# Phase-two output stores: completion semaphore split per output buffer, with its waits recounted and a debug print removed

A Trainium2 kernel in raw Bass, reviewed for correctness before it was run.

## The reference

~~~python
import numpy as np
import jax
import jax.numpy as jnp
def _softmax(x, axis=-1):
    return jax.nn.softmax(x, axis=axis)
def _gelu(x):
    return jax.nn.gelu(x, approximate=True)
def _silu(x):
    return jax.nn.silu(x)
def _sigmoid(x):
    return jax.nn.sigmoid(x)
def _layernorm(x, axis=-1, eps=1e-05):
    m = jnp.mean(x, axis=axis, keepdims=True)
    v = jnp.var(x, axis=axis, keepdims=True)
    return (x - m) / jnp.sqrt(v + eps)
def _scatter_add(tgt, idx, src, axis=0):
    return tgt.at[idx].add(src)
def _segment_sum(src, seg, n):
    return jax.ops.segment_sum(src, seg, n)
kernel_name = 'mk_adaln_d1_jaxref_r4_1d2b17'
def setup_inputs(seed: int=0):
    np.random.seed(seed)
    _w = jnp.asarray
    def _L0_attn_setup():
        import jax, jax.numpy as jnp
        import numpy as np
        HIDDEN = 1024
        HEAD_DIM = 128
        N_Q_HEADS = 32
        N_KV_HEADS = 8
        SLIDING_WINDOW = 256
        ROPE_THETA = 10000.0
        BATCH, SEQ = (1, 512)
        def _rope(t, pos):
            d = t.shape[-1]
            half = d // 2
            inv_freq = ROPE_THETA ** (-jnp.arange(half, dtype=jnp.float32) / half)
            ang = pos[:, None].astype(jnp.float32) * inv_freq[None, :]
            cos = jnp.cos(ang)[None, :, None, :]
            sin = jnp.sin(ang)[None, :, None, :]
            t1, t2 = (t[..., :half], t[..., half:])
            return jnp.concatenate([t1 * cos - t2 * sin, t1 * sin + t2 * cos], axis=-1)
        key = jax.random.key(seed)
        ks = jax.random.split(key, 5)
        w_scale = HIDDEN ** (-0.5)
        return {'x': jax.random.normal(ks[0], (BATCH, SEQ, HIDDEN), jnp.float32), 'wq': jax.random.normal(ks[1], (HIDDEN, N_Q_HEADS * HEAD_DIM), jnp.float32) * w_scale, 'wk': jax.random.normal(ks[2], (HIDDEN, N_KV_HEADS * HEAD_DIM), jnp.float32) * w_scale, 'wv': jax.random.normal(ks[3], (HIDDEN, N_KV_HEADS * HEAD_DIM), jnp.float32) * w_scale, 'wo': jax.random.normal(ks[4], (N_Q_HEADS * HEAD_DIM, HIDDEN), jnp.float32) * w_scale}
    _L0_attn_in = _L0_attn_setup()
    def _L0_ffn_setup():
        import jax, jax.numpy as jnp
        import numpy as np
        N_EXPERTS = 8
        TOP_K = 2
        D_MODEL = 1024
        RANK = 64
        key = jax.random.key(seed)
        k0, k1, k2, k3 = jax.random.split(key, 4)
        inputs = jax.random.normal(k0, (4, 512, D_MODEL), dtype=jnp.float32)
        gate_w = jax.random.normal(k1, (N_EXPERTS, D_MODEL), dtype=jnp.float32) * 0.02
        lora_A = jax.random.normal(k2, (N_EXPERTS, RANK, D_MODEL), dtype=jnp.float32) * 0.02
        lora_B = jax.random.normal(k3, (N_EXPERTS, D_MODEL, RANK), dtype=jnp.float32) * 0.02
        return {'inputs': inputs, 'gate_w': gate_w, 'lora_A': lora_A, 'lora_B': lora_B}
    _L0_ffn_in = _L0_ffn_setup()
    _L0_c = _w((lambda *s: np.random.randn(*s).astype(np.float32) * 0.05)(4, 1024))
    _L0_wmod = _w((lambda *s: np.random.randn(*s).astype(np.float32) * 0.05)(1024, 6 * 1024) * 1024 ** (-0.5))
    _d = {'L0_attn_x': _L0_attn_in['x'], 'L0_attn_wq': _L0_attn_in['wq'], 'L0_attn_wk': _L0_attn_in['wk'], 'L0_attn_wv': _L0_attn_in['wv'], 'L0_attn_wo': _L0_attn_in['wo'], 'L0_ffn_gate_w': _L0_ffn_in['gate_w'], 'L0_ffn_lora_A': _L0_ffn_in['lora_A'], 'L0_ffn_lora_B': _L0_ffn_in['lora_B'], 'L0_c': _L0_c, 'L0_wmod': _L0_wmod}
    _x0 = _d['L0_attn_x']
    _d['L0_attn_x'] = jax.random.normal(jax.random.fold_in(jax.random.key(seed), 1), (4, 512, 1024), dtype=_x0.dtype)
    del _x0
    return _d
def reference(L0_attn_x, L0_attn_wq, L0_attn_wk, L0_attn_wv, L0_attn_wo, L0_ffn_gate_w, L0_ffn_lora_A, L0_ffn_lora_B, L0_c, L0_wmod):
    def _L0_attn_ref(x, wq, wk, wv, wo):
        import jax, jax.numpy as jnp
        import numpy as np
        HIDDEN = 1024
        HEAD_DIM = 128
        N_Q_HEADS = 32
        N_KV_HEADS = 8
        SLIDING_WINDOW = 256
        ROPE_THETA = 10000.0
        BATCH, SEQ = (1, 512)
        def _rope(t, pos):
            d = t.shape[-1]
            half = d // 2
            inv_freq = ROPE_THETA ** (-jnp.arange(half, dtype=jnp.float32) / half)
            ang = pos[:, None].astype(jnp.float32) * inv_freq[None, :]
            cos = jnp.cos(ang)[None, :, None, :]
            sin = jnp.sin(ang)[None, :, None, :]
            t1, t2 = (t[..., :half], t[..., half:])
            return jnp.concatenate([t1 * cos - t2 * sin, t1 * sin + t2 * cos], axis=-1)
        B, S, _ = x.shape
        G = N_Q_HEADS // N_KV_HEADS
        sm_scale = HEAD_DIM ** (-0.5)
        q = (x @ wq).reshape(B, S, N_Q_HEADS, HEAD_DIM)
        k = (x @ wk).reshape(B, S, N_KV_HEADS, HEAD_DIM)
        v = (x @ wv).reshape(B, S, N_KV_HEADS, HEAD_DIM)
        pos = jnp.arange(S)
        q = _rope(q, pos)
        k = _rope(k, pos)
        qg = q.reshape(B, S, N_KV_HEADS, G, HEAD_DIM)
        scores = jnp.einsum('bqhgd,bshd->bhgqs', qg, k) * sm_scale
        i = pos[:, None]
        j = pos[None, :]
        allowed = (j <= i) & (j > i - SLIDING_WINDOW)
        neg = jnp.finfo(scores.dtype).min
        scores = jnp.where(allowed[None, None, None], scores, neg)
        attn = jax.nn.softmax(scores, axis=-1)
        out = jnp.einsum('bhgqs,bshd->bqhgd', attn, v).reshape(B, S, N_Q_HEADS * HEAD_DIM)
        return out @ wo
    def _L0_ffn_ref(inputs, gate_w, lora_A, lora_B):
        import jax, jax.numpy as jnp
        import numpy as np
        N_EXPERTS = 8
        TOP_K = 2
        D_MODEL = 1024
        RANK = 64
        x = inputs.reshape(-1, inputs.shape[-1])
        T = x.shape[0]
        gate_probs = jax.nn.softmax(x @ gate_w.T, axis=-1)
        weights, sel = jax.lax.top_k(gate_probs, TOP_K)
        weights = weights / jnp.sum(weights, axis=-1, keepdims=True)
        w_full = jnp.zeros((T, N_EXPERTS), dtype=x.dtype).at[jnp.arange(T)[:, None], sel].add(weights)
        out = jnp.zeros((T, D_MODEL), dtype=x.dtype)
        for e in range(N_EXPERTS):
            y = x @ lora_A[e].T @ lora_B[e].T
            out = out + w_full[:, e:e + 1] * y
        return out.reshape(inputs.shape[:-1] + (D_MODEL,))
    x = L0_attn_x
    mod = (_silu(L0_c) @ L0_wmod).reshape(L0_c.shape[0], 6, 1, -1)
    sa, ca, ga, sb, cb, gb = (mod[:, 0], mod[:, 1], mod[:, 2], mod[:, 3], mod[:, 4], mod[:, 5])
    ga = (2 * (ga >= 0) - 1) * jnp.maximum(jnp.abs(ga), 0.25)
    gb = (2 * (gb >= 0) - 1) * jnp.maximum(jnp.abs(gb), 0.25)
    h = _layernorm(x, axis=-1) * (1 + ca) + sa
    x = x + ga * _L0_attn_ref(h, L0_attn_wq, L0_attn_wk, L0_attn_wv, L0_attn_wo)
    h = _layernorm(x, axis=-1) * (1 + cb) + sb
    x = x + gb * _L0_ffn_ref(h, L0_ffn_gate_w, L0_ffn_lora_A, L0_ffn_lora_B)
    return x
_drawn_inputs = setup_inputs
def setup_inputs(seed=0):
    import zlib
    import numpy as np
    out = dict(_drawn_inputs(seed))
    spreads = {}
    factors = {'L0_ffn_gate_w': 3.524, 'L0_ffn_lora_A': 3.049, 'L0_ffn_lora_B': 3.055}
    for name, (base, spread) in spreads.items():
        noise = np.random.default_rng([zlib.crc32(name.encode()), seed]).standard_normal(out[name].shape)
        drawn = base * np.exp(spread * noise) if base else spread * noise
        out[name] = jnp.asarray(drawn.astype(out[name].dtype))
    for name, factor in factors.items():
        out[name] = (out[name] * factor).astype(out[name].dtype)
    return out
~~~

## The kernel before

This version failed with a semaphore race:

~~~text
SemaphoreRace: DVE (I-3431) waits for semaphore $208 u_out >= 16, which can be met by SP (I-277) (incremented it to 16) and also by SP (I-279) (incremented it to 32): on hardware the wait may pass after either.
~~~

Parts that the change does not touch are left out, as marked.

~~~python
from contextlib import ExitStack
import numpy as np
import concourse.bass as bass
from concourse import mybir
F32 = mybir.dt.float32
F32R = mybir.dt.float32r
U32 = mybir.dt.uint32
ALU = mybir.AluOpType
ACT = mybir.ActivationFunctionType
P = 128
BATCH, SEQ, D = 4, 512, 1024
HEADS, KV = 32, 8
GQ = HEADS // KV
HD = 128
WINDOW = 256
KT = D // P
QT = SEQ // P
UNITS = QT * GQ
SCALE = HD ** -0.5
EPS = 1e-5
E, R = 8, 64
ET = E * R // P
TILES = BATCH * QT
FAR = 3.0e38
NEG = -3.0e38
GROUPS = BATCH * KV
NC = 10
FAST_N = 256
LA = 3
LAG = 3
V_TURN = LA + 2
def key_tiles(i):
    return list(range(max(0, i - WINDOW // P), i + 1))
def constants():
# ... lines 35 to 42 left out
    return {
# ... lines 44 to 47 left out
        "iota": np.tile(np.arange(E, dtype=np.float32), (P, 1)),
    }
def adaln_block(nc, x, wq, wk, wv, wo, gate_wT, lora_aT, lora_bT, c, wmod, cos, sin, mask, ident, iota, out):
    x_rows = x.rearrange("b s d -> (b s) d")
    out_rows = out.rearrange("b s d -> (b s) d")
    mod_d = nc.dram_tensor("mod_scratch", (6 * BATCH, D), F32, kind="Internal").ap()
    x1_d = nc.dram_tensor("x1_scratch", (BATCH * SEQ, D), F32, kind="Internal").ap()
    with ExitStack() as top:
        def sb(stack, name, shape, dt=F32):
            return stack.enter_context(nc.sbuf_tensor(name, shape, dt))
        def sem(name):
            return top.enter_context(nc.semaphore(name))
        bank = [top.enter_context(nc.psum_tensor(f"bank{i}", [P, 512], F32)) for i in range(8)]
# ... lines 61 to 77 left out
        LNB = [5, 6, 3, 4, 7]
        LATE = (2, 5, 3, 4)
        LATE_BANK = [7, 5, 7, 5]
        SLICES = len(LATE) * KT
        def late_slice(eng, i):
            part, k = LATE[i // KT], i % KT
            eng.dma_start(acc[:, i % 4, :], wmod[k * P:(k + 1) * P, part * D:(part + 1) * D]).then_inc(s_wp[i % 4], 16)
        def p0_sp(eng):
            eng.dma_start(c_in[:], c.rearrange("b (k p) -> (b k) p", p=P)).then_inc(s_c0, 16)
            eng.dma_start(ident_t[:], ident).then_inc(s_id, 16)
            load_chunk(eng, 0, 5, 0)
            for k in range(KT):
# ... lines 90 to 92 left out
                if k == 3:
                    for t, src in ((cos_t, cos), (sin_t, sin), (mask_t, mask)):
                        eng.dma_start(t[:], src).then_inc(s_cst, 16)
                j = {3: 0, 4: 1, 6: 2}.get(k)
# ... lines 97 to 157 left out
        def p0_dve(eng):
# ... lines 159 to 187 left out
            eng.wait_ge(s_mm1, SLICES)
            eng.memset(acc[:], 0.0).then_inc(s_acc0, 1)
        def pe_late_slices(eng, first, last):
            for i in range(first, last):
# ... lines 192 to 197 left out
                for j in range(4):
                    m = eng.matmul(bank[LATE_BANK[q]][32 * j:32 * j + 32, 0:256], cT[:, k, :], acc[:, i % 4, j * 256:(j + 1) * 256],
                                   start=k == 0, stop=k == KT - 1)
                m.then_inc(s_mm1, 1)
# ... lines 202 to 208 left out
        def p0_pe(eng):
# ... lines 210 to 227 left out
            for k in range(KT):
# ... lines 229 to 234 left out
                if k == KT - 1:
                    mk.then_inc(s_proj, 1)
                mq = mm3(eng, bank[1][:], sl(w_q, lambda t: t[:, k, 0:HD]), sl(hT, lambda t: t[:, k, :]), k == 0, k == KT - 1)
            mq.then_inc(s_proj, 1)
            pe_late_slices(eng, 0, 4)
            for h in range(1, GQ):
                pe_project(eng, 0, f"Q{h}", w_q, slice(h * HD, (h + 1) * HD), 1 - h % 2, {}, 4 * h)
            eng.wait_ge(s_wor, 1)
            for u in range(LA):
# ... lines 244 to 259 left out
        v_ = split_pair(p1, "v_", [P, QT, HD])
        w_q = split_pair(p1, "w_q", [P, KT, GQ * HD])
        w_k = split_pair(p1, "w_k", [P, KT, HD])
        w_v = split_pair(p1, "w_v", [P, KT, HD])
        hT = split_pair(p1, "hT", [P, KT, SEQ])
        acc = sb(p1, "acc", [P, QT, D])
        stage = [sb(p1, f"stage{i}", [P, 1024]) for i in range(2)]
        swapped = [sb(p1, f"swapped{i}", [P, SEQ]) for i in range(2)]
        rotated = [sb(p1, f"rotated{i}", [P, SEQ]) for i in range(2)]
# ... lines 269 to 277 left out
        sin_t = sb(p1, "sin_t", [P, SEQ])
        mask_t = sb(p1, "mask_t", [P, 3 * P])
        nbias = sb(p1, "nbias", [P, UNITS])
        rowsum = sb(p1, "rowsum", [P, UNITS])
# ... lines 282 to 285 left out
        with ExitStack() as a:
            pT = [split_pair(a, f"pT{i}", [P, 3, GQ * P]) for i in range(2)]
        with ExitStack() as a:
            xb = sb(a, "xb", [P, QT, D])
            ga_t = sb(a, "ga_t", [P, D])
            hf = [sb(a, f"hf{i}", [P, SEQ]) for i in range(2)]
        p1.close()
        s_cst = sem("s_cst")
# ... lines 294 to 308 left out
        LN_STEPS = 3 * QT + 8
# ... lines 310 to 322 left out
        def load_chunk(eng, slot, j, g):
            src, pat, kw = chunk_source(j, g)
            dst = stage[slot][:]
            if pat:
                dst = dst.rearrange(pat, **kw)
# ... lines 328 to 334 left out
        def chunk(j):
# ... lines 336 to 338 left out
            elif j <= 4:
                dst = sl(w_q, lambda w: w[:, 2 * (j - 1):2 * j, :])
            elif j == 5:
                dst = sl(w_k, lambda w: w[:])
            else:
                dst = sl(w_o, lambda w: w[:, j - 6, :])
            src = stage[slot][:]
            if len(dst[0].shape) == 3:
                src = src.rearrange("p (k n) -> p k n", n=dst[0].shape[2])
# ... lines 348 to 389 left out
        SBANK = [bank[2], bank[3], bank[4]]
# ... lines 391 to 402 left out
        OBANK = [bank[7], bank[1]]
# ... lines 404 to 420 left out
        def pe_values(eng, n, i):
# ... lines 422 to 427 left out
            for b, kt in enumerate(kts):
                m = mm3(eng, OBANK[i % 2][:], sl(v_, lambda v: v[:, kt, :]), sl(pT[i % 2], lambda p: p[:, b, :]), b == 0, b == len(kts) - 1)
            m.then_inc(s_pv, 1)
        K_AT = (1, 2, 3, 5, 7, 12, 13, 14)
# ... lines 432 to 459 left out
        def pe_qv(eng, n):
            for h in range(GQ):
                waits = {2 * q: (s_split, 10 * n + 4 + q) for q in range(4)} if h == 0 else {}
                pe_project(eng, n, f"Q{h}", w_q, slice(h * HD, (h + 1) * HD), 1 - h % 2, waits)
            eng.wait_ge(s_wor, 8 * n + 1)
            for u in range(LA):
# ... lines 466 to 497 left out
        OUT_STEP = {GQ * i + GQ + 1 + LAG: i for i in range(QT - 2)}
# ... lines 499 to 523 left out
        def act_attention(eng, n, b):
            for s in range(UNITS + LAG):
# ... lines 526 to 533 left out
                if 0 <= u < UNITS:
# ... lines 535 to 541 left out
                    nk = len(key_tiles(i))
                    eng.activation(pT[i % 2][0][:, 0:nk, h * P:(h + 1) * P],
                                   bank[5 + u % 2][:, 0:nk * P].rearrange("p (b q) -> p b q", q=P), ACT.Copy).then_inc(s_pth, 1)
                if s < UNITS:
# ... lines 546 to 599 left out
        LN_VAR = 3 * QT + 1
# ... lines 601 to 614 left out
        def dve_wo(eng, n, half):
            t, cc = divmod(half, 2)
            eng.wait_ge(s_wo, 8 * n + half + 2)
            a = acc[:, t, cc * 512:(cc + 1) * 512]
            eng.tensor_tensor(a, SBANK[half % 3][:], a, ALU.add).then_inc(s_wor, 1)
        def dve_outputs(eng, n, i):
# ... lines 621 to 624 left out
        def dve_attention(eng, n):
            for s in range(UNITS + LAG):
                if s < UNITS:
                    w = P * len(key_tiles(s // GQ))
                    eng.wait_ge(s_S, UNITS * n + s + 1)
                    if s >= GQ:
                        eng.wait_ge(s_T, UNITS * n + s - GQ + 1)
                    plain(eng.tensor_tensor_reduce(prob[:, s % GQ, 0:w], SBANK[s % 3][:, 0:w], mask_t[:, 3 * P - w:3 * P], -SCALE, FAR,
                                             ALU.add, ALU.min, nbias[:, s:s + 1])).then_inc(s_msk, 1)
                if 1 <= s < UNITS + 1:
# ... lines 635 to 637 left out
                if 0 <= u < UNITS:
                    i, h = divmod(u, GQ)
                    nk = len(key_tiles(i))
                    eng.wait_ge(s_pth, UNITS * n + u + 1)
                    hi, lo = (p[:, 0:nk, h * P:(h + 1) * P] for p in pT[i % 2])
                    eng.tensor_tensor(lo, bank[5 + u % 2][:, 0:nk * P].rearrange("p (b q) -> p b q", q=P), hi.bitcast(F32),
                                      ALU.subtract).then_inc(s_ptl, 1)
# ... lines 645 to 661 left out
            def after():
                eng.wait_ge(semaphore, base + cnt[0])
            for t in range(ntile):
                wait_x(t)
                do(plain(eng.bn_stats(st[:, t, 0, :], xt(t)[:, 0:512])))
                do(eng.bn_stats(st[:, t, 1, :], xt(t)[:, 512:1024]))
                after()
                do(plain(eng.bn_aggr(mv_[:, t, :], st[:, t, :, :].rearrange("p a s -> p (a s)"))))
                fill(t)
            after()
            do(eng.tensor_scalar(lv[:, 0, :], mv_[:, :, 1], EPS, None, ALU.add))
            wait_sq()
            do(eng.reciprocal(lv[:, 1, :], lv[:, 1, :])); after()
            do(eng.tensor_tensor(lv[:, 2, :], lv[:, 1, :], lv[:, 1, :], ALU.mult)); after()
            do(eng.tensor_tensor(lv[:, 2, :], lv[:, 2, :], lv[:, 0, :], ALU.mult)); after()
            do(eng.tensor_scalar(lv[:, 2, :], lv[:, 2, :], -0.5, 1.5, ALU.mult, ALU.add)); after()
            do(eng.tensor_tensor(lv[:, 3, :], lv[:, 2, :], lv[:, 1, :], ALU.mult)); after()
            do(eng.tensor_scalar(lv[:, 4, :], mv_[:, :, 0], -1.0, None, ALU.mult)); after()
            do(eng.tensor_tensor(lv[:, 5, :], lv[:, 4, :], lv[:, 3, :], ALU.mult)); after()
            assert cnt[0] == steps, cnt
        def dve_ln_mod(eng, b):
            eng.tensor_copy(modcur[:, 0, :, :], modT[0][:, bass.ds(b, 1), :, :].rearrange("p o s k -> p (o s) k")).then_inc(s_mc1, 1)
        def dve_ln_stats(eng, b1, xloads, fill):
            ln_ops(eng, lambda t: xb[:, t, :], stats, mv, lnv, LN_STEPS, LN_STEPS * b1, s_ln, QT,
                   lambda t: eng.wait_ge(s_xb[t], 16 * xloads), lambda: eng.wait_ge(s_sq, b1 + 1), fill)
        def dve_ln_normalise(eng, b1):
            for t in range(QT):
                eng.tensor_scalar(xb[:, t, :], xb[:, t, :], lnv[:, 3, t:t + 1], lnv[:, 5, t:t + 1], ALU.mult, ALU.add).then_inc(s_xn, 1)
        def dve_ln_chunk(eng, b1, k):
            eng.wait_ge(s_lnh, KT * b1 + k + 1)
            eng.tensor_tensor(hT[1][:, k, :], rotated[k % 2][:], hT[0][:, k, :].bitcast(F32), ALU.subtract).then_inc(s_h, 1)
        def p1_dve(eng):
            last = BATCH - 1
            with eng.Fori(0, last) as b:
                dve_groups(eng, b)
                n = b * KV + (KV - 1)
                dve_ln_mod(eng, b + 1)
                dve_ln_stats(eng, b + 1, 2 * b + 2, lambda t: dve_wo(eng, n, t))
                dve_ln_normalise(eng, b + 1)
                dve_wo(eng, n, 4)
                dve_wo(eng, n, 5)
                for k in range(KT):
                    dve_ln_chunk(eng, b + 1, k)
                dve_wo(eng, n, 6)
                dve_wo(eng, n, 7)
                for t in range(QT):
                    if t == QT // 2:
                        dve_rope(eng, n + 1, 0)
                    dve_residual(eng, b, t, 2 * b + 3)
                dve_rope(eng, n + 1, 1)
                dve_rope(eng, n + 1, 2)
                eng.wait_ge(s_fin, 2 * QT * b + 2 * QT)
                eng.memset(acc[:], 0.0).then_inc(s_acc0, 1)
                for t in range(QT):
                    dve_stats2(eng, t, xb[:, t, :], mvb[:, t, :], STATS2 * b + 3 * t)
                eng.wait_ge(s_st2, STATS2 * b + 3 * QT)
                eng.tensor_copy(mv2[:, bass.ds(b, 1), :, :].rearrange("p o t s -> p (o t s)"), mvb[:].rearrange("p t s -> p (t s)")).then_inc(s_st2, 1)
                dve_rope(eng, n + 1, 3)
                dve_rope(eng, n + 1, 4)
            dve_groups(eng, last)
        def dve_groups(eng, b):
            with eng.Fori(1, KV) as g:
                n = b * KV + g
                dve_attention(eng, n - 1)
                eng.wait_ge(s_acc0, b + 1)
                dve_wo(eng, n - 1, 0)
                dve_rope(eng, n, 0)
                for half in range(1, 8):
                    dve_wo(eng, n - 1, half)
                for r in range(1, 1 + GQ):
                    dve_rope(eng, n, r)
            dve_attention(eng, b * KV + (KV - 1))
        def dve_residual(eng, b, t, xloads):
            if t == 0:
                eng.wait_ge(s_ga, 16 * b + 16)
            eng.wait_ge(s_wor, 8 * (KV * (b + 1) - 1) + 2 * t + 3)
            eng.tensor_tensor(acc[:, t, :], acc[:, t, :], ga_t[:], ALU.mult).then_inc(s_fin, 1)
            eng.wait_ge(s_fin, 2 * QT * b + 2 * t + 1)
            eng.wait_ge(s_xb[t], 16 * xloads)
            eng.tensor_tensor(xb[:, t, :], xb[:, t, :], acc[:, t, :], ALU.add).then_inc(s_fin, 1)
        p2 = ExitStack()
        bT_hi = sb(p2, "bT_hi", [P, ET, D], F32R)
        x1s = [None, sb(p2, "x1s1", [P, QT, D])]
        us = [sb(p2, f"us{i}", [P, E, R]) for i in range(2)]
        usT = [split_pair(p2, f"usT{i}", [P, ET, P]) for i in range(3)]
        h2_lo = [None] * 4 + [sb(p2, f"h2_lo{k}", [P, SEQ], F32R) for k in range(4, KT)]
        aT_hi = sb(p2, "aT_hi", [P, KT, E * R], F32R)
        with ExitStack() as a:
            a_raw = sb(a, "a_raw", [P, KT, E * R])
        aT_lo = sb(p2, "aT_lo", [P, KT, E * R], F32R)
        with ExitStack() as a:
            b_raw = sb(a, "b_raw", [P, ET, D])
        bT_lo = sb(p2, "bT_lo", [P, ET, D], F32R)
        x1s[0] = sb(p2, "x1s0", [P, QT, D])
        xn = sb(p2, "xn", [P, QT, D])
        yo = [sb(p2, f"yo{i}", [P, D]) for i in range(2)]
        gb = [sb(p2, f"gb{i}", [P, D]) for i in range(2)]
        h2_hi = [sb(p2, f"h2_hi{k}", [P, SEQ], F32R) for k in range(KT)]
        h2_lo[0:4] = [sb(p2, f"h2_lo{k}", [P, SEQ], F32R) for k in range(4)]
        lgT = sb(p2, "lgT", [E, SEQ])
        gT = split_pair(p2, "gT", [P, KT, E])
        g_raw = sb(p2, "g_raw", [P, KT, E])
        iota_t = sb(p2, "iota_t", [P, E])
        logit = sb(p2, "logit", [P, QT, E])
        top8 = sb(p2, "top8", [P, QT, E])
        idx8 = sb(p2, "idx8", [P, QT, E], U32)
        idxf = sb(p2, "idxf", [P, QT, 2])
        gv = sb(p2, "gv", [P, 5, QT])
        oneh = sb(p2, "oneh", [P, 2, QT, E])
        wfull = sb(p2, "wfull", [P, QT, E])
        print("p2 smalls end", wfull, mask_t, pT[0][0], hf[0], aT_hi, w_q[0], acc, yo[0], stage[0], h2_hi[0])
        p2.close()
        u_a = sem("u_a"); u_b = sem("u_b"); u_g = sem("u_g"); u_x = [sem("u_x0"), sem("u_x1")]; u_gb = [sem("u_gb0"), sem("u_gb1")]
        u_gh = sem("u_gh"); u_ah = sem("u_ah"); u_bh = sem("u_bh"); u_gl = sem("u_gl"); u_al = sem("u_al"); u_bl = sem("u_bl")
        u_ln = sem("u_ln"); u_sq = sem("u_sq"); u_xn = sem("u_xn"); u_lnT = sem("u_lnT"); u_aff = sem("u_aff"); u_lnh = sem("u_lnh"); u_h2 = sem("u_h2")
        u_G = sem("u_G"); u_lg = sem("u_lg"); u_GT = sem("u_GT"); u_gate = sem("u_gate"); u_e = sem("u_e")
        u_U = sem("u_U"); u_us = sem("u_us"); u_TU = sem("u_TU"); u_uh = sem("u_uh"); u_ul = sem("u_ul")
        u_Y = sem("u_Y"); u_y = sem("u_y"); u_ya = sem("u_ya"); u_out = sem("u_out"); s_x3 = sem("s_x3")
        LAST = GROUPS - 1
        CHAIN = 8
        GATE = 2 * QT + 11
        def sp_x1(eng, t):
            if t == BATCH - 1:
                eng.wait_ge(s_x3, 16 * QT)
            else:
                eng.wait_ge(s_x1, 16 * QT * (t + 1) + 16)
            eng.dma_start(x1s[t % 2][:], x1_d[t * SEQ:(t + 1) * SEQ, :].rearrange("(i p) d -> p i d", p=P)).then_inc(u_x[t % 2], 16)
        def sp_gb(eng, t):
            eng.dma_start(gb[t % 2][:], mod_d[5 * BATCH + t:5 * BATCH + t + 1, :].broadcast_to([P, D])).then_inc(u_gb[t % 2], 16)
        def p2_sp(eng):
            eng.wait_ge(s_proj, 6 * GROUPS + 1)
            eng.wait_ge(s_split, 10 * GROUPS + 2)
            sp_x1(eng, 0)
            eng.dma_start(a_raw[:], lora_aT).then_inc(u_a, 16)
            eng.dma_start(b_raw[:], lora_bT).then_inc(u_b, 16)
            eng.wait_ge(s_pv, QT * GROUPS)
            eng.dma_start(g_raw[:], gate_wT).then_inc(u_g, 16)
            eng.dma_start(iota_t[:], iota).then_inc(u_g, 16)
            eng.wait_ge(s_wo, 8 * GROUPS + 1)
            sp_x1(eng, 1)
            eng.wait_ge(s_md[1], 64)
            for t in range(QT):
                eng.wait_ge(s_fin, 2 * QT * (BATCH - 1) + 2 * t + 2)
                eng.dma_start(x1_d[(BATCH - 1) * SEQ + t * P:(BATCH - 1) * SEQ + (t + 1) * P, :], xb[:, t, :]).then_inc(s_x3, 16)
            sp_gb(eng, 0)
            sp_gb(eng, 1)
            for t in range(BATCH):
                for i in range(QT):
                    g = t * QT + i
                    rows = out_rows[g * P:(g + 1) * P, :]
                    if g < TILES - 1:
                        eng.wait_ge(u_ya, 2 * g + 2)
                        eng.dma_start(rows, yo[i % 2][:]).then_inc(u_out, 16)
                    else:
                        for half in range(2):
                            cs = slice(half * 512, (half + 1) * 512)
                            eng.wait_ge(u_ya, 2 * g + half + 1)
                            eng.dma_start(rows[:, cs], yo[i % 2][:, cs]).then_inc(u_out, 16)
                if t + 2 < BATCH:
                    sp_x1(eng, t + 2)
                    sp_gb(eng, t + 2)
            eng.wait_ge(u_out, 16 * (TILES + 1))
        def act_sqrt2(eng, r):
            cols = slice(0, QT * (BATCH - 1)) if r == 0 else slice(QT * (BATCH - 1), QT * BATCH)
            eng.wait_ge(u_ln, CHAIN * r + 1)
            eng.activation(lnv2[:, 1, cols], lnv2[:, 0, cols], ACT.Sqrt).then_inc(u_sq, 1)
        def act_normalise2(eng, t):
            eng.wait_ge(u_x[t % 2], 16 * (t // 2 + 1))
            eng.wait_ge(u_ln, CHAIN if t < BATCH - 1 else 2 * CHAIN)
            if t:
                eng.wait_ge(u_lnT, KT * t)
            for i in range(QT):
                g = t * QT + i
                ins = eng.activation(xn[:, i, :], x1s[t % 2][:, i, :], ACT.Identity, bias=lnv2[:, 5, g:g + 1], scale=lnv2[:, 3, g:g + 1])
            ins.then_inc(u_xn, 1)
        def act_ln2_chunk(eng, t, k):
            v = KT * t + k
            eng.wait_ge(u_lnT, v + 1)
            if v >= 2:
                eng.wait_ge(u_h2, v - 1)
            eng.activation(hf[k % 2][:], bank[6 + k % 2][:], ACT.Identity, bias=modT[1][:, t, 0, k:k + 1],
                           scale=modT[1][:, t, 1, k:k + 1]).then_inc(u_aff, 1)
            eng.wait_ge(u_aff, v + 1)
            eng.activation(h2_hi[k][:], hf[k % 2][:], ACT.Copy).then_inc(u_lnh, 1)
        def act_a_hi(eng, c):
            eng.activation(aT_hi[:, 2 * c:2 * c + 2, :], a_raw[:, 2 * c:2 * c + 2, :], ACT.Copy).then_inc(u_ah, 1)
        def act_u(eng, t, i):
            g = t * QT + i
            eng.wait_ge(u_TU, g + 1)
            if g >= 3:
                eng.wait_ge(u_Y, 2 * (g - 2))
            eng.activation(usT[g % 3][0][:], bank[5][:].rearrange("p (c q) -> p c q", q=P), ACT.Copy).then_inc(u_uh, 1)
        def p2_act(eng):
            act_sqrt2(eng, 0)
            act_normalise2(eng, 0)
            eng.wait_ge(u_g, 32)
            eng.activation(gT[0][:], g_raw[:], ACT.Copy).then_inc(u_gh, 1)
            eng.wait_ge(u_a, 16)
            eng.wait_ge(s_split, 10 * GROUPS + 2)
            for k in range(KT):
                if k < 4:
                    act_a_hi(eng, k)
                act_ln2_chunk(eng, 0, k)
            for t in range(BATCH):
                eng.wait_ge(u_G, t + 1)
                eng.activation(lgT[:], bank[4][0:E, :], ACT.Copy).then_inc(u_lg, 1)
                eng.wait_ge(u_gate, GATE * t + QT + 2)
                eng.activation(gv[:, 1, :], gv[:, 0, :], ACT.Exp).then_inc(u_e, 1)
                if t == 0:
                    eng.wait_ge(u_b, 16)
                    eng.wait_ge(s_wo, 8 * GROUPS + 1)
                    for c in range(ET):
                        eng.activation(bT_hi[:, c, :], b_raw[:, c, :], ACT.Copy).then_inc(u_bh, 1)
                if t == BATCH - 2:
                    act_sqrt2(eng, 1)
                more = t + 1 < BATCH
                if more:
                    act_normalise2(eng, t + 1)
                act_u(eng, t, 0)
                act_u(eng, t, 1)
                for k in range(KT):
                    if more:
                        act_ln2_chunk(eng, t + 1, k)
                    if k in (0, 2):
                        act_u(eng, t, 2 + k // 2)
        def p2_pool(eng):
            eng.wait_ge(u_gh, 1)
            eng.tensor_tensor(gT[1][:], g_raw[:], gT[0][:].bitcast(F32), ALU.subtract).then_inc(u_gl, 1)
            for c in range(4):
                eng.wait_ge(u_ah, c + 1)
                ks = slice(2 * c, 2 * c + 2)
                eng.tensor_tensor(aT_lo[:, ks, :], a_raw[:, ks, :], aT_hi[:, ks, :].bitcast(F32), ALU.subtract).then_inc(u_al, 1)
            for c in range(ET):
                eng.wait_ge(u_bh, c + 1)
                eng.tensor_tensor(bT_lo[:, c, :], b_raw[:, c, :], bT_hi[:, c, :].bitcast(F32), ALU.subtract).then_inc(u_bl, 1)
            for g in range(TILES - 1):
                t, i = divmod(g, QT)
                for half in range(2):
                    cs = slice(half * 512, (half + 1) * 512)
                    eng.wait_ge(u_y, 2 * g + half + 1)
                    plain(eng.tensor_tensor(yo[i % 2][:, cs], yo[i % 2][:, cs], x1s[t % 2][:, i, cs], ALU.add)).then_inc(u_ya, 1)
        def dve_stats2(eng, t, src, dst, base):
            eng.wait_ge(s_st2, base)
            plain(eng.bn_stats(st2[:, t, 0, :], src[:, 0:512])).then_inc(s_st2, 1)
            eng.bn_stats(st2[:, t, 1, :], src[:, 512:1024]).then_inc(s_st2, 1)
            eng.wait_ge(s_st2, base + 2)
            plain(eng.bn_aggr(dst, st2[:, t, :, :].rearrange("p a s -> p (a s)"))).then_inc(s_st2, 1)
        def dve_chain2(eng, r, between):
            cols = slice(0, QT * (BATCH - 1)) if r == 0 else slice(QT * (BATCH - 1), QT * BATCH)
            m = mv2[:].rearrange("p b t s -> p (b t) s")[:, cols, :]
            lv = [lnv2[:, i, cols] for i in range(6)]
            base = CHAIN * r
            eng.wait_ge(s_st2, STATS2 * (BATCH - 1) + (0 if r == 0 else 3 * QT))
            eng.tensor_scalar(lv[0], m[:, :, 1], EPS, None, ALU.add).then_inc(u_ln, 1)
            between()
            eng.wait_ge(u_sq, r + 1)
            eng.reciprocal(lv[1], lv[1]).then_inc(u_ln, 1)
            eng.wait_ge(u_ln, base + 2)
            eng.tensor_tensor(lv[2], lv[1], lv[1], ALU.mult).then_inc(u_ln, 1)
            eng.wait_ge(u_ln, base + 3)
            eng.tensor_tensor(lv[2], lv[2], lv[0], ALU.mult).then_inc(u_ln, 1)
            eng.wait_ge(u_ln, base + 4)
            eng.tensor_scalar(lv[2], lv[2], -0.5, 1.5, ALU.mult, ALU.add).then_inc(u_ln, 1)
            eng.wait_ge(u_ln, base + 5)
            eng.tensor_tensor(lv[3], lv[2], lv[1], ALU.mult).then_inc(u_ln, 1)
            eng.tensor_scalar(lv[4], m[:, :, 0], -1.0, None, ALU.mult).then_inc(u_ln, 1)
            eng.wait_ge(u_ln, base + 7)
            eng.tensor_tensor(lv[5], lv[4], lv[3], ALU.mult).then_inc(u_ln, 1)
        def dve_h2(eng, t, k):
            eng.wait_ge(u_lnh, KT * t + k + 1)
            eng.tensor_tensor(h2_lo[k][:], hf[k % 2][:], h2_hi[k][:].bitcast(F32), ALU.subtract).then_inc(u_h2, 1)
        def dve_gate(eng, t):
            base = GATE * t
            cnt = [0]
            def do(ins):
                cnt[0] += 1
                ins.then_inc(u_gate, 1)
            def after():
                eng.wait_ge(u_gate, base + cnt[0])
            eng.wait_ge(u_GT, t + 1)
            if t:
                eng.wait_ge(u_us, QT * t)
            do(eng.tensor_copy(logit[:].rearrange("p i e -> p (i e)"), bank[4][:, 0:QT * E])); after()
            for i in range(QT):
                do(plain(eng.max(top8[:, i, :], logit[:, i, :])))
            after()
            do(eng.tensor_tensor(gv[:, 0, :], top8[:, :, 1], top8[:, :, 0], ALU.subtract))
            for i in range(QT):
                do(plain(eng.max_index(idx8[:, i, :], top8[:, i, :], logit[:, i, :])))
            assert cnt[0] == 2 * QT + 2
            after()
            do(eng.tensor_copy(idxf[:], idx8[:, :, 0:2])); after()
            spread = iota_t[:].unsqueeze(1).broadcast_to([P, QT, E])
            for z in range(2):
                do(eng.tensor_tensor(oneh[:, z, :, :], spread, idxf[:, :, z:z + 1].broadcast_to([P, QT, E]), ALU.is_equal))
            eng.wait_ge(u_e, t + 1)
            do(eng.tensor_scalar(gv[:, 2, :], gv[:, 1, :], 1.0, None, ALU.add)); after()
            do(eng.reciprocal(gv[:, 3, :], gv[:, 2, :])); after()
            do(eng.tensor_tensor(gv[:, 4, :], gv[:, 3, :], gv[:, 1, :], ALU.mult)); after()
            for z in range(2):
                do(eng.tensor_tensor(oneh[:, z, :, :], oneh[:, z, :, :], gv[:, 3 + z, :].unsqueeze(2).broadcast_to([P, QT, E]), ALU.mult))
            after()
            do(eng.tensor_tensor(wfull[:], oneh[:, 0, :, :], oneh[:, 1, :, :], ALU.add)); after()
            assert cnt[0] == GATE, cnt
        def dve_us(eng, t, i):
            g = t * QT + i
            eng.wait_ge(u_U, g + 1)
            if g >= 2:
                eng.wait_ge(u_TU, g - 1)
            eng.tensor_tensor(us[i % 2][:], bank[2 + i % 2][:].rearrange("p (e r) -> p e r", r=R),
                              wfull[:, i, :].unsqueeze(2).broadcast_to([P, E, R]), ALU.mult).then_inc(u_us, 1)
        def dve_u(eng, t, i):
            g = t * QT + i
            eng.wait_ge(u_uh, g + 1)
            eng.tensor_tensor(usT[g % 3][1][:], bank[5][:].rearrange("p (c q) -> p c q", q=P), usT[g % 3][0][:].bitcast(F32),
                              ALU.subtract).then_inc(u_ul, 1)
        def dve_y(eng, t, i, half):
            g = t * QT + i
            cs = slice(half * 512, (half + 1) * 512)
            eng.wait_ge(u_gb[t % 2], 16 * (t // 2 + 1))
            eng.wait_ge(u_Y, 2 * g + half + 1)
            if g >= 2:
                eng.wait_ge(u_out, 16 * (g - 1))
            y = yo[i % 2][:, cs]
            eng.tensor_tensor(y, bank[half][:], gb[t % 2][:, cs], ALU.mult).then_inc(u_y, 1)
            if g == TILES - 1:
                eng.wait_ge(u_y, 2 * g + half + 1)
                eng.tensor_tensor(y, y, x1s[t % 2][:, i, cs], ALU.add).then_inc(u_ya, 1)
        def p2_dve(eng):
            res = lambda t: dve_residual(eng, BATCH - 1, t, 2 * (BATCH - 1) + 2)
            dve_chain2(eng, 0, lambda: dve_wo(eng, LAST, 0))
            for half in range(1, 4):
                dve_wo(eng, LAST, half)
            res(0)
            for half in range(4, 8):
                dve_wo(eng, LAST, half)
                dve_h2(eng, 0, half - 4)
                if half == 5:
                    res(1)
            for k in range(4, KT):
                dve_h2(eng, 0, k)
            res(2)
            for t in range(BATCH):
                dve_gate(eng, t)
                dve_us(eng, t, 0)
                if t == 0:
                    res(3)
                dve_us(eng, t, 1)
                if t == BATCH - 2:
                    eng.wait_ge(u_x[1], 32)
                    for i in range(QT):
                        dve_stats2(eng, i, x1s[1][:, i, :], mv2[:, BATCH - 1, i, :], STATS2 * (BATCH - 1) + 3 * i)
                    dve_chain2(eng, 1, lambda: None)
                dve_us(eng, t, 2)
                dve_u(eng, t, 0)
                dve_us(eng, t, 3)
                dve_u(eng, t, 1)
                for k in range(KT):
                    if t + 1 < BATCH:
                        dve_h2(eng, t + 1, k)
                    dve_y(eng, t, k // 2, k % 2)
                    if k in (0, 2):
                        dve_u(eng, t, 2 + k // 2)
        def pe_ln2_chunk(eng, t, k):
            v = KT * t + k
            if k == 0:
                eng.wait_ge(u_xn, t + 1)
                if t == 0:
                    eng.wait_ge(s_ptl, UNITS * GROUPS)
                    eng.wait_ge(s_ol, QT * GROUPS)
            if v >= 2:
                eng.wait_ge(u_aff, v - 1)
            for i in range(QT):
                m = eng.transpose(bank[6 + k % 2][:, i * P:(i + 1) * P], xn[:, i, k * P:(k + 1) * P], ident_t[:])
            m.then_inc(u_lnT, 1)
        def pe_gate(eng, t, k):
            eng.wait_ge(u_h2, KT * t + k + 1)
            if k == 0:
                if t:
                    eng.wait_ge(u_us, QT * t)
                else:
                    eng.wait_ge(s_wor, 8 * LAST + 7)
                    eng.wait_ge(u_gl, 1)
            m = mm3(eng, bank[4][0:E, :], sl(gT, lambda g: g[:, k, :]), (h2_hi[k][:], h2_lo[k][:]), k == 0, k == KT - 1)
            if k == KT - 1:
                m.then_inc(u_G, 1)
        def pe_up(eng, t, i):
            g = t * QT + i
            if g >= 2:
                eng.wait_ge(u_us, g - 1)
            else:
                eng.wait_ge(s_wor, 8 * LAST + 8 + i)
                eng.wait_ge(u_al, 4)
            ts = slice(i * P, (i + 1) * P)
            for k in range(KT):
                if i == 0 and k == 3:
                    eng.wait_ge(u_lg, t + 1)
                    for j in range(QT):
                        m = eng.transpose(bank[4][:, j * E:(j + 1) * E], lgT[:, j * P:(j + 1) * P], ident_t[0:E, 0:E])
                    m.then_inc(u_GT, 1)
                m = mm3(eng, bank[2 + i % 2][:], (h2_hi[k][:, ts], h2_lo[k][:, ts]), (aT_hi[:, k, :], aT_lo[:, k, :]), k == 0, k == KT - 1)
            m.then_inc(u_U, 1)
        def pe_turn_u(eng, t, i):
            g = t * QT + i
            eng.wait_ge(u_us, g + 1)
            if g:
                eng.wait_ge(u_ul, g)
            for cc in range(ET):
                m = eng.transpose(bank[5][:, cc * P:(cc + 1) * P], us[i % 2][:, 2 * cc:2 * cc + 2, :].rearrange("p e r -> p (e r)"), ident_t[:])
            m.then_inc(u_TU, 1)
        def pe_down(eng, t, i, half):
            g = t * QT + i
            if g == 0:
                eng.wait_ge(u_bl, ET)
            if half == 0:
                eng.wait_ge(u_ul, g + 1)
            if g:
                eng.wait_ge(u_y, 2 * (g - 1) + half + 1)
            ds_ = slice(half * 512, (half + 1) * 512)
            for cc in range(ET):
                m = mm3(eng, bank[half][:], sl(usT[g % 3], lambda u: u[:, cc, :]), (bT_hi[:, cc, ds_], bT_lo[:, cc, ds_]), cc == 0, cc == ET - 1)
            m.then_inc(u_Y, 1)
        def p2_pe(eng):
            for half in range(8):
                if half >= 4:
                    pe_ln2_chunk(eng, 0, half - 4)
                pe_wo(eng, LAST, half)
            for t in range(BATCH):
                for k in range(KT):
                    if t == 0 and k % 2 == 0:
                        pe_ln2_chunk(eng, 0, 4 + k // 2)
                    pe_gate(eng, t, k)
                pe_up(eng, t, 0)
# ... lines 1095 to 1137 left out
_INS = {"L0_attn_x": "x", "L0_attn_wq": "wq", "L0_attn_wk": "wk", "L0_attn_wv": "wv", "L0_attn_wo": "wo",
# ... lines 1139 to 1147 left out
def kernel(**inputs):
# ... lines 1149 to 1153 left out
    for name, a in given.items():
        arrays[f"in_{name}"] = a
        args[name] = nc.dram_tensor(f"in_{name}", a.shape, mybir.dt.from_np(a.dtype), kind="ExternalInput").ap()
    args["out"] = nc.dram_tensor("out", (BATCH, SEQ, D), F32, kind="ExternalOutput").ap()
# ... lines 1158 to 1161 left out
~~~

## The change

The output stores of the second phase shared one completion semaphore, so stores from the two `yo` buffers could stand in for each other when the VectorE waited to reuse a buffer. The change gives each `yo` buffer its own semaphore, `u_out[0]` and `u_out[1]`, and recounts the reuse wait and the final drain. It also drops a leftover allocation print.

~~~diff
--- before.py
+++ after.py
@@ -768,16 +768,15 @@
         idxf = sb(p2, "idxf", [P, QT, 2])
         gv = sb(p2, "gv", [P, 5, QT])
         oneh = sb(p2, "oneh", [P, 2, QT, E])
         wfull = sb(p2, "wfull", [P, QT, E])
-        print("p2 smalls end", wfull, mask_t, pT[0][0], hf[0], aT_hi, w_q[0], acc, yo[0], stage[0], h2_hi[0])
         p2.close()
         u_a = sem("u_a"); u_b = sem("u_b"); u_g = sem("u_g"); u_x = [sem("u_x0"), sem("u_x1")]; u_gb = [sem("u_gb0"), sem("u_gb1")]
         u_gh = sem("u_gh"); u_ah = sem("u_ah"); u_bh = sem("u_bh"); u_gl = sem("u_gl"); u_al = sem("u_al"); u_bl = sem("u_bl")
         u_ln = sem("u_ln"); u_sq = sem("u_sq"); u_xn = sem("u_xn"); u_lnT = sem("u_lnT"); u_aff = sem("u_aff"); u_lnh = sem("u_lnh"); u_h2 = sem("u_h2")
         u_G = sem("u_G"); u_lg = sem("u_lg"); u_GT = sem("u_GT"); u_gate = sem("u_gate"); u_e = sem("u_e")
         u_U = sem("u_U"); u_us = sem("u_us"); u_TU = sem("u_TU"); u_uh = sem("u_uh"); u_ul = sem("u_ul")
-        u_Y = sem("u_Y"); u_y = sem("u_y"); u_ya = sem("u_ya"); u_out = sem("u_out"); s_x3 = sem("s_x3")
+        u_Y = sem("u_Y"); u_y = sem("u_y"); u_ya = sem("u_ya"); u_out = [sem("u_out0"), sem("u_out1")]; s_x3 = sem("s_x3")
         LAST = GROUPS - 1
         CHAIN = 8
         GATE = 2 * QT + 11
         def sp_x1(eng, t):
@@ -810,18 +809,19 @@
                     g = t * QT + i
                     rows = out_rows[g * P:(g + 1) * P, :]
                     if g < TILES - 1:
                         eng.wait_ge(u_ya, 2 * g + 2)
-                        eng.dma_start(rows, yo[i % 2][:]).then_inc(u_out, 16)
+                        eng.dma_start(rows, yo[i % 2][:]).then_inc(u_out[i % 2], 16)
                     else:
                         for half in range(2):
                             cs = slice(half * 512, (half + 1) * 512)
                             eng.wait_ge(u_ya, 2 * g + half + 1)
-                            eng.dma_start(rows[:, cs], yo[i % 2][:, cs]).then_inc(u_out, 16)
+                            eng.dma_start(rows[:, cs], yo[i % 2][:, cs]).then_inc(u_out[i % 2], 16)
                 if t + 2 < BATCH:
                     sp_x1(eng, t + 2)
                     sp_gb(eng, t + 2)
-            eng.wait_ge(u_out, 16 * (TILES + 1))
+            eng.wait_ge(u_out[0], 16 * (TILES // 2))
+            eng.wait_ge(u_out[1], 16 * (TILES // 2 + 1))
         def act_sqrt2(eng, r):
             cols = slice(0, QT * (BATCH - 1)) if r == 0 else slice(QT * (BATCH - 1), QT * BATCH)
             eng.wait_ge(u_ln, CHAIN * r + 1)
             eng.activation(lnv2[:, 1, cols], lnv2[:, 0, cols], ACT.Sqrt).then_inc(u_sq, 1)
@@ -980,9 +980,9 @@
             cs = slice(half * 512, (half + 1) * 512)
             eng.wait_ge(u_gb[t % 2], 16 * (t // 2 + 1))
             eng.wait_ge(u_Y, 2 * g + half + 1)
             if g >= 2:
-                eng.wait_ge(u_out, 16 * (g - 1))
+                eng.wait_ge(u_out[i % 2], 16 * (g // 2))
             y = yo[i % 2][:, cs]
             eng.tensor_tensor(y, bank[half][:], gb[t % 2][:, cs], ALU.mult).then_inc(u_y, 1)
             if g == TILES - 1:
                 eng.wait_ge(u_y, 2 * g + half + 1)
~~~

## The check

The check is the build for the chip, then a run in the instruction-level simulator with its race detector on. The run must end, and the outputs must be finite and agree with the reference within bounds. The ways it can end:

A. it passes
B. a data race: two accesses to the same memory (SBUF, PSUM or DRAM) that nothing orders, a PSUM bank conflict among them
C. a semaphore race: a wait that different increments can meet, or an increment or clear that is not ordered with a wait and can change what the wait sees
D. deadlock or hang: instructions wait on each other for ever, whether the build finds the cycle, the simulator stops, or the run times out
E. NaN or inf turns up in an output or on the way
F. wrong values: finite, but they differ from the reference by more than the check allows
G. a read of memory that was never written or still holds another tile's data, or an access out of bounds
H. the build refuses the kernel: no space, an operand or instruction that the hardware rules do not allow, or a check of the builder such as low-precision accumulation
I. the chip stops the program with an error

## The review, before the run

**The split semaphore.** `QT` is 4, so `i % 2` equals `g % 2`.
- Tile g waits for `16 * (g // 2)` on its parity, which is the number of earlier tiles using that buffer: g=2 needs 16, g=3 needs 16, g=14 needs 112, g=15 needs 112.
- The store of tile g is issued only after `u_ya >= 2 * g + 2`, which follows both halves of `dve_y(g)`. Two stores of one parity are therefore never in flight together before the tail. The reported race on `u_out` is closed.

**Tail of `u_out[1]`.** The half-0 store of g=15 can raise it from 112 to 128 before DVE's half-1 wait for 112. DVE already passed the same threshold at half 0, so tile 13's store is ordered before that wait. Safe.

**Final drain.** Even tiles give 8 stores, 128. Odd tiles give 7 plus two half stores, 144. Both match `16 * (TILES // 2)` and `16 * (TILES // 2 + 1)`.

**`u_ya`, the least trusted place.** Every other phase-two semaphore in the visible code has one incrementing engine or is waited on for its full total. `u_ya` has two incrementing engines.
- Pool increments it for `range(TILES - 1)`, 30 times. DVE increments it for g=15 with `eng.tensor_tensor(y, y, x1s[t % 2][:, i, cs], ALU.add).then_inc(u_ya, 1)`.
- SP stores tile 14 after `eng.wait_ge(u_ya, 2 * g + 2)`, which is 30. The intended meaning is that Pool finished (14,0) as 29 and (14,1) as 30.
- DVE at (15,0) waits for `u_gb[1] >= 32`, `u_Y >= 31`, `u_out[1] >= 112` and its own `u_y >= 31`.
- `u_out[1] >= 112` proves only that tile 13's store finished, so only Pool's first 28 increments are ordered before it.
- `u_Y >= 31` comes from `pe_down(15,0)`, which waits for `u_y >= 29` and `u_ul >= 16`, both DVE increments. Neither involves Pool on tile 14.
- Pool(14,1) and DVE(15,0) are therefore unordered. If Pool is late, 28 + Pool(14,0) + DVE(15,0) reaches 30, and SP stores `yo[0]` while Pool has not yet added x1 to its second half.
- DVE(15,0) is also not ordered after SP's wait for 30, because nothing in it depends on tile 14's store.

The usual timing hides this, since one `pe_down` normally outlasts Pool's half-tile add. A detector working from ordering should still see two increments able to meet one wait. This is the same kind of report that stopped the previous version.

**Other buffers checked.**
- `x1s` and `gb` reload: `sp_x1(t + 2)` and `sp_gb(t + 2)` follow all of batch t's `u_ya` waits. Safe.
- `bank[half]`: `u_y >= 2*(g-1)+half+1` precedes the overwrite. Safe.
- `bank[5]`: `u_ul >= g`. Safe.
- `bank[2 + i % 2]`: `u_us >= g-1`. Safe.
- `usT[g % 3]`: `u_Y >= 2*(g-2)` covers g-3. `us`: `u_TU >= g-1`. Safe.
- `xn`, `hf`, `bank[6]` and `bank[7]`: `u_lnT`, `u_h2` and `u_aff` counts are right.
- `dve_gate` makes 19 increments, equal to `GATE`. `dve_chain2` makes 8, equal to `CHAIN`.
- Deadlock: DVE's `u_x[1] >= 32` at t=2 needs batch 1's completed outputs and, through `s_x3`, the last batch's `x1_d` stores, whose residual adds DVE makes by t=0. No cycle.
- Space: one extra semaphore, numbered just above 208, stays under the 256 that the Trainium skill's overview page gives.
- Layout, dtypes and arithmetic are unchanged. The earlier run stopped at the first `u_out` wait, so later numerics were never compared, and some code is hidden.

Chances: A 25%, B 4%, C 62%, D 2%, E 1%, F 3%, G 1%, H 1%, I 1%.

Forecast: C.

## The result

The version failed with a semaphore race.

~~~text
SemaphoreRace: DVE (I-3765) increments semaphore 207:u_ya from 30 to 31 and is not ordered after SP (I-311)'s wait for it >= 30, which can be met by Pool (I-447) (incremented it to 29), Pool (I-449) (incremented it to 30) and also by Pool (I-447) (incremented it to 29) and this update: on hardware the wait may pass after either.
~~~

## The repair

A later version passed the same check. Against the failing version:

~~~diff
--- before.py
+++ after.py
@@ -769,19 +769,19 @@
         gv = sb(p2, "gv", [P, 5, QT])
         oneh = sb(p2, "oneh", [P, 2, QT, E])
         wfull = sb(p2, "wfull", [P, QT, E])
         p2.close()
         u_a = sem("u_a"); u_b = sem("u_b"); u_g = sem("u_g"); u_x = [sem("u_x0"), sem("u_x1")]; u_gb = [sem("u_gb0"), sem("u_gb1")]
         u_gh = sem("u_gh"); u_ah = sem("u_ah"); u_bh = sem("u_bh"); u_gl = sem("u_gl"); u_al = sem("u_al"); u_bl = sem("u_bl")
         u_ln = sem("u_ln"); u_sq = sem("u_sq"); u_xn = sem("u_xn"); u_lnT = sem("u_lnT"); u_aff = sem("u_aff"); u_lnh = sem("u_lnh"); u_h2 = sem("u_h2")
         u_G = sem("u_G"); u_lg = sem("u_lg"); u_GT = sem("u_GT"); u_gate = sem("u_gate"); u_e = sem("u_e")
         u_U = sem("u_U"); u_us = sem("u_us"); u_TU = sem("u_TU"); u_uh = sem("u_uh"); u_ul = sem("u_ul")
-        u_Y = sem("u_Y"); u_y = sem("u_y"); u_ya = sem("u_ya"); u_out = [sem("u_out0"), sem("u_out1")]; s_x3 = sem("s_x3")
+        u_Y = sem("u_Y"); u_y = sem("u_y"); u_ya = sem("u_ya"); u_yl = sem("u_yl"); u_out = [sem("u_out0"), sem("u_out1")]; s_x3 = sem("s_x3")
         LAST = GROUPS - 1
         CHAIN = 8
         GATE = 2 * QT + 11
         def sp_x1(eng, t):
             if t == BATCH - 1:
                 eng.wait_ge(s_x3, 16 * QT)
             else:
                 eng.wait_ge(s_x1, 16 * QT * (t + 1) + 16)
             eng.dma_start(x1s[t % 2][:], x1_d[t * SEQ:(t + 1) * SEQ, :].rearrange("(i p) d -> p i d", p=P)).then_inc(u_x[t % 2], 16)
@@ -808,19 +808,19 @@
                 for i in range(QT):
                     g = t * QT + i
                     rows = out_rows[g * P:(g + 1) * P, :]
                     if g < TILES - 1:
                         eng.wait_ge(u_ya, 2 * g + 2)
                         eng.dma_start(rows, yo[i % 2][:]).then_inc(u_out[i % 2], 16)
                     else:
                         for half in range(2):
                             cs = slice(half * 512, (half + 1) * 512)
-                            eng.wait_ge(u_ya, 2 * g + half + 1)
+                            eng.wait_ge(u_yl, half + 1)
                             eng.dma_start(rows[:, cs], yo[i % 2][:, cs]).then_inc(u_out[i % 2], 16)
                 if t + 2 < BATCH:
                     sp_x1(eng, t + 2)
                     sp_gb(eng, t + 2)
             eng.wait_ge(u_out[0], 16 * (TILES // 2))
             eng.wait_ge(u_out[1], 16 * (TILES // 2 + 1))
         def act_sqrt2(eng, r):
             cols = slice(0, QT * (BATCH - 1)) if r == 0 else slice(QT * (BATCH - 1), QT * BATCH)
             eng.wait_ge(u_ln, CHAIN * r + 1)
@@ -980,19 +980,19 @@
             cs = slice(half * 512, (half + 1) * 512)
             eng.wait_ge(u_gb[t % 2], 16 * (t // 2 + 1))
             eng.wait_ge(u_Y, 2 * g + half + 1)
             if g >= 2:
                 eng.wait_ge(u_out[i % 2], 16 * (g // 2))
             y = yo[i % 2][:, cs]
             eng.tensor_tensor(y, bank[half][:], gb[t % 2][:, cs], ALU.mult).then_inc(u_y, 1)
             if g == TILES - 1:
                 eng.wait_ge(u_y, 2 * g + half + 1)
-                eng.tensor_tensor(y, y, x1s[t % 2][:, i, cs], ALU.add).then_inc(u_ya, 1)
+                eng.tensor_tensor(y, y, x1s[t % 2][:, i, cs], ALU.add).then_inc(u_yl, 1)
         def p2_dve(eng):
             res = lambda t: dve_residual(eng, BATCH - 1, t, 2 * (BATCH - 1) + 2)
             dve_chain2(eng, 0, lambda: dve_wo(eng, LAST, 0))
             for half in range(1, 4):
                 dve_wo(eng, LAST, half)
             res(0)
             for half in range(4, 8):
                 dve_wo(eng, LAST, half)
                 dve_h2(eng, 0, half - 4)
~~~

## Which parts matter

Each of these was run through the same check:

- only the part of the repair at lines 778 to 778 (from `u_Y = sem("u_Y"); u_y = sem("u_y"); u_ya = sem("u_ya"); u_out = [sem("`) of the failing version: failed with a semaphore race, as before
- the repair without its part at lines 817 to 817 (from `eng.wait_ge(u_ya, 2 * g + half + 1)`) of the failing version: deadlocked ("DeadlockException: Deadlock detected! / simulate(): machine quiescent with 5 timeline(s) still parked — deadlock: /   core 0 I-313: parked on SemWait { wait: SyncWait { sync_type: semaphore, id: 207, ant_name: Some("u_ya"), wait_mode: sem_ge_imm, wait_value: Some(31), wait_reg: None }, receive_overhead_ns: 0 }")
- the repair without its part at lines 989 to 989 (from `eng.tensor_tensor(y, y, x1s[t % 2][:, i, cs], ALU.add).then_inc(u_ya, `) of the failing version: failed with a semaphore race, as before

## Why

**The lines.** Two engines increment `u_ya`. Pool does it for every half tile in `for g in range(TILES - 1)`. DVE does it only for the last tile, with `eng.tensor_tensor(y, y, x1s[t % 2][:, i, cs], ALU.add).then_inc(u_ya, 1)`. SP gates each whole-tile store with `eng.wait_ge(u_ya, 2 * g + 2)`.

**The arithmetic.** `TILES` is 16. Pool gives two increments per tile, so tiles 0 to 13 bring `u_ya` to 28, and tile 14 brings it to 29 and 30. These are the two Pool updates the tool names. SP's wait for 30 is the one with g = 14. The DVE update "from 30 to 31" is the first half of g = 15.

**Why nothing orders them.** Before that update, `dve_y` for g = 15 waits for four things:
- `u_gb[1]` at 32, a load issued after batch 1's stores.
- `u_out[1]` at 16 * 7 = 112, the stores of odd tiles up to 13. This proves only Pool's first 28 increments.
- `u_Y` at 31. The `pe_down` behind it waits for `u_y` and `u_ul`, both DVE's own.
- `u_y` at 31, also DVE's own.

Tile 14's store counts on `u_out[0]`, which DVE does not wait for here. Pool's work on tile 14 uses `yo[0]`, while DVE is in `yo[1]`, so no buffer reuse links the two.

Pool's 29 plus the DVE update can therefore make 30 while Pool's second add to tile 14 is outstanding. By the same reading, both DVE halves on top of 28 would also make 30; the tool names only the first pairing. In the simulated run the update came late, at 30, and the detector objected to the missing order.

**Relation to the change.** The diff changes no increment of `u_ya` and no wait on it; it touches only the line that declares it, for the sake of `u_out`. The old wait, `16 * (g - 1)` on one `u_out`, was meant to cover tiles 0 to 13 and so did not cover tile 14 either. The earlier run stopped at the `u_out` race, which the change removed. Whether the old version alone would also have reported `u_ya` was not run.

**The repair.** The runs of parts decide.
- Moving the DVE increment to `u_yl` (line 989) removes the race: the repair without it fails as before. After it only Pool raises `u_ya`, so 30 means both halves of tile 14.
- The SP wait (line 817) must move with it. In SP's code the wait for 31 comes after tile 14's store. Without the move, Pool's last increment leaves `u_ya` at 30, and DVE's adds for g = 15 raise only `u_yl`. The run parked on `u_ya` at 31, a count that `u_ya` no longer reaches.
- The new semaphore (line 778) alone changes nothing: the race stays. The other two lines need its name.

This is a cure. The count now has one producer, and tile 15's half stores wait for 1 and 2 from DVE alone. No part of the repair is unrelated. The `u_out` waits and the final drain are the same in the version that passed.

**Not settled.** The deadlock text prints one of the five parked timelines. No run shows wrong output from this race.

## On a chip

By the code, it could do harm: SP could store tile 14 from `yo[0]` before Pool has added `x1s` to all of it, so part of those output rows could lack the residual, and nothing in the kernel would detect it. The Trainium skill's architecture overview says that engines run in parallel and synchronise only through semaphores, so no hardware order closes the gap. How often the timing would allow it is not shown.

## The review in hindsight

The review was right in letter and in place. The deciding step was to list every wait in `dve_y` for g = 15 and ask whether any reaches Pool's work on tile 14: "`u_out[1] >= 112` proves only that tile 13's store finished". It then named the increments that could meet SP's wait for 30, and added "DVE(15,0) is also not ordered after SP's wait for 30", which is what the tool reported.

Small flaws remain. It gave only the pairing of one Pool and one DVE increment; by the same waits, both DVE halves on top of 28 also reach 30. It also wrote that "one `pe_down` normally outlasts Pool's half-tile add" without working out either duration. The update "from 30 to 31" agrees with the order it expected, but not necessarily with the reason given.

## What to carry to other kernels

When two engines increment one semaphore and a wait takes an intermediate count meant for the first engine alone, check that the second engine's first increment is ordered after that wait, or after all the first engine's increments that the wait counts; a total that adds up does not show it. Look hardest at a last trip that moves work to another engine, and give that engine its own semaphore. Move the increment and its wait together: here the wait left on the old semaphore deadlocked. After curing one semaphore race, examine the other shared counters, since a run that stopped at the first report says nothing of the waits and increments it had not reached.
